# A change to a kernel

A Trainium2 kernel in Tile. Each change is traced through the code before it is run; then its result is given, and at the end why.

## The inputs

From the reference program:

~~~python
kernel_name = 'mk_sandwich_d2_jaxref_r8_b8f403'
~~~

The reference program's inputs, by name, type and shape:

~~~text
L0_attn_x: float32 [4, 1024, 128]
L0_attn_W_in: float32 [512, 128]
L0_attn_conv_w: float32 [256, 1, 3]
L0_attn_conv_b: float32 [256]
L0_attn_W_xproj: float32 [40, 256]
L0_attn_W_dt: float32 [256, 8]
L0_attn_b_dt: float32 [256]
L0_attn_A_log: float32 [256, 16]
L0_attn_D: float32 [256]
L0_attn_W_out: float32 [128, 256]
L0_ffn_gate_w: float32 [8, 128]
L0_ffn_W1: float32 [8, 128, 512]
L0_ffn_b1: float32 [8, 512]
L0_ffn_W2: float32 [8, 512, 128]
L0_ffn_b2: float32 [8, 128]
L0_ffn_sW1: float32 [128, 512]
L0_ffn_sb1: float32 [512]
L0_ffn_sW2: float32 [512, 128]
L0_ffn_sb2: float32 [128]
L1_attn_Wq: float32 [128, 512]
L1_attn_Wkv: float32 [128, 1024]
L1_attn_Wout: float32 [512, 128]
L1_attn_lambda_q1: float32 [32]
L1_attn_lambda_k1: float32 [32]
L1_attn_lambda_q2: float32 [32]
L1_attn_lambda_k2: float32 [32]
L1_attn_gamma: float32 [64]
L1_ffn_ln1_w: float32 [128]
L1_ffn_ln1_b: float32 [128]
L1_ffn_ln2_w: float32 [128]
L1_ffn_ln2_b: float32 [128]
L1_ffn_smha_sim: float32 [128, 8]
L1_ffn_smha_gates: float32 [8]
L1_ffn_q_proj: float32 [8, 128, 128]
L1_ffn_k_proj: float32 [8, 128, 128]
L1_ffn_v_proj: float32 [8, 128, 128]
L1_ffn_o_proj: float32 [8, 128, 128]
L1_ffn_moe_sim: float32 [128, 8]
L1_ffn_moe_gates: float32 [8]
L1_ffn_w1: float32 [8, 128, 128]
L1_ffn_w2: float32 [8, 128, 128]
~~~

## The kernel

This version passes the check below.

~~~python
import math
from contextlib import ExitStack
import concourse.bass as bass
import concourse.tile as tile
from concourse import mybir
from concourse._compat import with_exitstack
from concourse.masks import make_causal_mask, make_identity
F32 = mybir.dt.float32
AF = mybir.ActivationFunctionType
ALU = mybir.AluOpType
AX = mybir.AxisListType
PSUM = bass.MemoryType.PSUM
DRAM = bass.MemoryType.DRAM
P = 128
B, T, C = 4, 1024, 128
NB = T // P
HALF = 512
LN_EPS = 1e-5
NS, DTR, DE = 16, 8, 256
NPROJ = DTR + 2 * NS
E, FF = 8, 512
NK = FF // P
H, HD = 8, 32
LAMBDA_INIT = 0.8 - 0.6 * math.exp(-0.3 * 1)
RMS_EPS = 1e-8
LAG = 3
V_CW, V_CB, V_BDT, V_D, V_A = 0, 3, 4, 5, 6
NV = V_A + NS
def bc(ap, shape):
    return ap.unsqueeze(len(shape) - 1).to_broadcast(shape)
@with_exitstack
def model_kernel(ctx: ExitStack, tc: tile.TileContext, a: dict, out: bass.AP):
    nc = tc.nc
    const = ctx.enter_context(tc.tile_pool(name="const", bufs=1))
    small = ctx.enter_context(tc.tile_pool(name="small", bufs=3))
    x_d = a["x"].rearrange("b (n p) c -> b p n c", p=P)
    out_d = out.rearrange("b (n p) c -> b p n c", p=P)
    xs = [const.tile([P, NB, C], F32, name=f"x{b}") for b in range(B)]
    nc.sync.dma_start(xs[0], x_d[0])
    wa = tc.alloc_tile_pool(name="wa", bufs=1, side="right")
    def load(pool, name, shape, src, eng):
        t = pool.tile(shape, F32, name=name)
        eng.dma_start(t, src)
        return t
    vec = load(wa, "vec", [P, 2, NV], a["vec"].rearrange("(h p) v -> p h v", p=P), nc.scalar)
    w_in = load(wa, "w_in", [P, 2 * DE], a["w_in"], nc.scalar)
    w_x = load(wa, "w_x", [P, 2, NPROJ], a["w_x"].rearrange("(h p) r -> p h r", p=P), nc.scalar)
    w_dt = load(wa, "w_dt", [DTR, DE], a["w_dt"], nc.scalar)
    w_o = load(wa, "w_o", [P, 2, C], a["w_o"].rearrange("(h p) c -> p h c", p=P), nc.scalar)
    for b in range(1, B):
        nc.sync.dma_start(xs[b], x_d[b])
    gate_w = load(wa, "gate_w", [P, E], a["gate_w"], nc.sync)
    b1 = load(wa, "b1", [P, (E + 1) * NK], a["b1"], nc.sync)
    b2 = load(wa, "b2", [E + 1, C], a["b2"], nc.sync)
    w1 = wa.tile([P, E + 1, FF], F32, name="w1")
    w2 = wa.tile([P, E + 1, NK, C], F32, name="w2")
    nc.sync.dma_start(w1[:, 0:E, :], a["w1"].rearrange("e c f -> c e f"))
    nc.sync.dma_start(w1[:, E, :], a["sw1"])
    nc.sync.dma_start(w2[:, 0:E, :, :], a["w2"].rearrange("e (k p) c -> p e k c", p=P))
    nc.sync.dma_start(w2[:, E, :, :], a["sw2"].rearrange("(k p) c -> p k c", p=P))
    ident = const.tile([P, P], F32, name="ident")
    make_identity(nc, ident)
    eps = const.tile([P, 1], F32, name="eps")
    nc.vector.memset(eps, LN_EPS)
    before = const.tile([P, E, E], F32, name="before")
    nc.vector.memset(before, 0.0)
    for e in range(1, E):
        nc.vector.memset(before[:, e, 0:e], 1.0)
    sel = wa.tile([E + 1, E, P], F32, name="sel")
    nc.vector.tensor_copy(sel, bc(ident[0 : E + 1, 0:E], [E + 1, E, P]))
    def ln_stats(src, n):
        st = small.tile([P, NB, 6], F32, name="ln_st")
        mv = small.tile([P, NB, 2], F32, name="ln_mv")
        for i in range(n):
            nc.vector.bn_stats(st[:, i, :], src[:, i, :])
            nc.vector.bn_aggr(mv[:, i, :], st[:, i, :])
        sd = small.tile([P, NB], F32, name="ln_sd")
        nc.scalar.activation(sd[:, 0:n], mv[:, 0:n, 1], AF.Sqrt, bias=eps)
        rs = small.tile([P, NB], F32, name="ln_rs")
        nc.vector.reciprocal(rs[:, 0:n], sd[:, 0:n])
        return mv, rs
    def layernorm(dst, src, n):
        mv, rs = ln_stats(src, n)
        for i in range(n):
            nc.vector.tensor_scalar(
                dst[:, i, :], src[:, i, :], mv[:, i, 0:1], rs[:, i : i + 1], ALU.subtract, ALU.mult
            )
    def add_layernorm(dst, src, n, pool):
        y = pool.tile([P, n, C], F32, name="ln_y")
        layernorm(y, src, n)
        nc.vector.tensor_tensor(dst, dst, y, ALU.add)
    def transpose_blocks(dst, src, n, pool, tag):
        for g in range(0, n, 4):
            ps = pool.tile([P, HALF], F32, name="tr_ps", tag=tag)
            m = min(4, n - g)
            for i in range(m):
                nc.tensor.transpose(ps[:, i * P : (i + 1) * P], src[:, g + i, :], ident)
            nc.scalar.copy(dst[:, g * P : (g + m) * P], ps[:, 0 : m * P])
    def top2(dst, v, n, pool):
        shape = [P, n, E, E]
        other = v.unsqueeze(2).to_broadcast(shape)
        own = v.unsqueeze(3).to_broadcast(shape)
        gt = pool.tile(shape, F32, name="t2_gt")
        eq = pool.tile(shape, F32, name="t2_eq")
        nc.vector.tensor_tensor(gt, other, own, ALU.is_gt)
        nc.vector.tensor_tensor(eq, other, own, ALU.is_equal)
        nc.vector.tensor_tensor(eq, eq, before.unsqueeze(1).to_broadcast(shape), ALU.mult)
        nc.vector.tensor_tensor(gt, gt, eq, ALU.add)
        rank = pool.tile([P, n, E], F32, name="t2_rank")
        nc.vector.tensor_reduce(rank, gt, AX.X, ALU.add)
        nc.vector.tensor_single_scalar(dst, rank, 2.0, ALU.is_lt)
    def normalized(dst, w, n, pool):
        s = pool.tile([P, n], F32, name="nm_s")
        nc.vector.tensor_reduce(s, w, AX.X, ALU.add)
        r = pool.tile([P, n], F32, name="nm_r")
        nc.vector.reciprocal(r, s)
        nc.vector.tensor_tensor(dst, w, bc(r, [P, n, E]), ALU.mult)
    with ExitStack() as ph:
        p1 = ph.enter_context(tc.tile_pool(name="m1", bufs=1))
        p2 = ph.enter_context(tc.tile_pool(name="m2", bufs=2))
        ps = ph.enter_context(tc.tile_pool(name="m_ps", bufs=4, space=PSUM))
        ps_y = ph.enter_context(tc.tile_pool(name="m_psy", bufs=1, space=PSUM))
        dr = ph.enter_context(tc.tile_pool(name="m_dram", bufs=2, space=DRAM))
        neg_a = wa.tile([P, 2, NS], F32, name="neg_a")
        nc.scalar.activation(neg_a, vec[:, :, V_A : V_A + NS], AF.Exp)
        nc.vector.tensor_scalar_mul(neg_a, neg_a, -1.0)
        for b in range(B):
            xn = p1.tile([P, NB, C], F32, name="m_xn")
            layernorm(xn, xs[b], NB)
            xnT = p1.tile([P, T], F32, name="m_xnT")
            transpose_blocks(xnT, xn, NB, ps, "mps")
            u = p1.tile([P, 2, T + 2], F32, name="m_u")
            nc.gpsimd.memset(u[:, :, 0:1], 0.0)
            nc.gpsimd.memset(u[:, :, T + 1 : T + 2], 0.0)
            zs = p2.tile([P, 2, T], F32, name="m_zs")
            for j in range(4):
                for h in range(2):
                    cols = slice(h * HALF, (h + 1) * HALF)
                    pp = ps.tile([P, HALF], F32, name="m_pp", tag="mps")
                    nc.tensor.matmul(pp, w_in[:, j * P : (j + 1) * P], xnT[:, cols], start=True, stop=True)
                    if j < 2:
                        nc.vector.tensor_copy(u[:, j, 1 + h * HALF : 1 + (h + 1) * HALF], pp)
                    else:
                        nc.scalar.activation(zs[:, j - 2, cols], pp, AF.Silu)
            uc = p2.tile([P, 2, T], F32, name="m_uc")
            for j in range(2):
                cv = p2.tile([P, T], F32, name="m_cv", tag="m_tmp")
                nc.vector.tensor_scalar_mul(cv, u[:, j, 0:T], vec[:, j, V_CW : V_CW + 1])
                for k in range(1, 3):
                    nc.vector.scalar_tensor_tensor(
                        cv, u[:, j, k : k + T], vec[:, j, V_CW + k : V_CW + k + 1], cv, ALU.mult, ALU.add
                    )
                nc.scalar.activation(uc[:, j, :], cv, AF.Silu, bias=vec[:, j, V_CB : V_CB + 1])
            proj = p1.tile([NPROJ, T], F32, name="m_proj")
            for h in range(2):
                cols = slice(h * HALF, (h + 1) * HALF)
                pp = ps.tile([P, HALF], F32, name="m_pp", tag="mps")
                for j in range(2):
                    nc.tensor.matmul(pp[0:NPROJ, :], w_x[:, j, :], uc[:, j, cols], start=j == 0, stop=j == 1)
                nc.scalar.copy(proj[:, cols], pp[0:NPROJ, :])
            bc_d = dr.tile([NPROJ, T], F32, name="m_bcd")
            nc.sync.dma_start(bc_d, proj)
            delta = p2.tile([P, 2, T], F32, name="m_delta")
            du = p2.tile([P, 2, T], F32, name="m_du")
            for j in range(2):
                ex = p2.tile([P, T], F32, name="m_ex", tag="m_tmp")
                lg = p2.tile([P, T], F32, name="m_lg", tag="m_lg", bufs=1)
                bdt = vec[:, j, V_BDT : V_BDT + 1]
                for h in range(2):
                    cols = slice(h * HALF, (h + 1) * HALF)
                    pp = ps.tile([P, HALF], F32, name="m_pp", tag="mps")
                    nc.tensor.matmul(pp, w_dt[:, j * P : (j + 1) * P], proj[0:DTR, cols], start=True, stop=True)
                    nc.scalar.activation(ex[:, cols], pp, AF.Abs, bias=bdt)
                    nc.vector.tensor_scalar(delta[:, j, cols], pp, bdt, 0.0, ALU.add, ALU.max)
                nc.scalar.activation(ex, ex, AF.Exp, scale=-1.0)
                nc.scalar.activation(lg, ex, AF.Ln, bias=1.0)
                nc.vector.tensor_tensor(delta[:, j, :], delta[:, j, :], lg, ALU.add)
                nc.vector.tensor_scalar(lg, ex, 1.0, -1.0, ALU.add, ALU.add)
                nc.vector.tensor_tensor(ex, ex, lg, ALU.subtract)
                nc.vector.tensor_tensor(delta[:, j, :], delta[:, j, :], ex, ALU.add)
                nc.vector.tensor_tensor(du[:, j, :], delta[:, j, :], uc[:, j, :], ALU.mult)
            y_ps = [ps_y.tile([P, T], F32, name=f"m_y{j}") for j in range(2)]
            for n in range(NS):
                bt = p2.tile([P, T], F32, name="m_bt")
                nc.sync.dma_start(bt, bc_d[DTR + n, :].partition_broadcast(P))
                ct = p2.tile([P, T], F32, name="m_ct")
                nc.sync.dma_start(ct, bc_d[DTR + NS + n, :].partition_broadcast(P))
                for j in range(2):
                    da = p2.tile([P, T], F32, name="m_da")
                    nc.scalar.activation(da, delta[:, j, :], AF.Exp, scale=neg_a[:, j, n : n + 1])
                    hb = p2.tile([P, T], F32, name="m_hb")
                    nc.vector.tensor_tensor(hb, du[:, j, :], bt, ALU.mult)
                    hh = p2.tile([P, T], F32, name="m_hh")
                    nc.vector.tensor_tensor_scan(hh, da, hb, 0.0, ALU.mult, ALU.add)
                    nc.vector.tensor_tensor(hb, hh, ct, ALU.mult)
                    for h in range(2):
                        cols = slice(h * HALF, (h + 1) * HALF)
                        nc.tensor.matmul(y_ps[j][:, cols], ident, hb[:, cols], start=n == 0, stop=n == NS - 1)
            y = uc
            for j in range(2):
                nc.vector.scalar_tensor_tensor(
                    y[:, j, :], uc[:, j, :], vec[:, j, V_D : V_D + 1], y_ps[j], ALU.mult, ALU.add
                )
                nc.vector.tensor_tensor(y[:, j, :], y[:, j, :], zs[:, j, :], ALU.mult)
            for g in range(2):
                po = ps.tile([P, 4, C], F32, name="m_po", tag="mps")
                for i in range(4):
                    t0 = (g * 4 + i) * P
                    for j in range(2):
                        nc.tensor.matmul(po[:, i, :], y[:, j, t0 : t0 + P], w_o[:, j, :], start=j == 0, stop=j == 1)
                add_layernorm(xs[b][:, g * 4 : g * 4 + 4, :], po, 4, small)
    wb = ctx.enter_context(tc.tile_pool(name="wb", bufs=1, reuse_waits="tile"))
    w_q = load(wb, "w_q", [P, 2 * H * HD], a["w_q"], nc.sync)
    w_kv = load(wb, "w_kv", [P, 4 * H * HD], a["w_kv"], nc.sync)
    w_out = load(wb, "w_out", [P, 4, C], a["w_out"].rearrange("(k p) c -> p k c", p=P), nc.sync)
    lams = load(wb, "lams", [P, 4, HD], a["lams"].partition_broadcast(P).rearrange("p (k d) -> p k d", k=4), nc.sync)
    gam = load(wb, "gam", [P, 1], a["gam"].unsqueeze(1), nc.sync)
    lnw = load(wb, "lnw", [P, 4, C], a["lnw"].partition_broadcast(P).rearrange("p (k d) -> p k d", k=4), nc.sync)
    sims = load(wb, "sims", [P, 2 * E], a["sims"], nc.sync)
    gates = load(wb, "gates", [P, 2 * E], a["gates"].partition_broadcast(P), nc.sync)
    ew = {}
    for nm in ("q_proj", "k_proj", "v_proj", "o_proj", "e_w1", "e_w2"):
        ew[nm] = load(wb, nm, [P, E, P], a[nm].rearrange("e c h -> c e h"), nc.sync)
    def expert_bcast(combT, e, cols, pool, tag):
        k = combT.shape[0]
        bp = pool.tile([P, HALF], F32, name="eb_ps", tag=tag)
        nc.tensor.matmul(bp, sel[0:k, e, :], combT[:, cols], start=True, stop=True)
        return bp
    def comb_transpose(dst, src, k, pool, tag):
        for g in range(2):
            tp = pool.tile([P, HALF], F32, name="ct_ps", tag=tag)
            for i in range(4):
                nc.tensor.transpose(tp[0:k, i * P : (i + 1) * P], src[:, g * 4 + i, :], ident)
            nc.scalar.copy(dst[:, g * HALF : (g + 1) * HALF], tp[0:k, :])
    with ExitStack() as ph:
        p1 = ph.enter_context(tc.tile_pool(name="f1", bufs=1))
        p2 = ph.enter_context(tc.tile_pool(name="f2", bufs=2))
        p3 = ph.enter_context(tc.tile_pool(name="f3", bufs=3))
        ps_h = ph.enter_context(tc.tile_pool(name="f_psh", bufs=3, space=PSUM))
        ps_b = ph.enter_context(tc.tile_pool(name="f_psb", bufs=2, space=PSUM))
        ps_y = ph.enter_context(tc.tile_pool(name="f_psy", bufs=2, space=PSUM))
        ps_t = ph.enter_context(tc.tile_pool(name="f_pst", bufs=1, space=PSUM))
        for b in range(B):
            xn = p2.tile([P, NB, C], F32, name="f_xn")
            layernorm(xn, xs[b], NB)
            xnT = p2.tile([P, T], F32, name="f_xnT")
            transpose_blocks(xnT, xn, NB, ps_t, "fpt")
            lg = ps_t.tile([P, NB, E], F32, name="f_lg", tag="fpt")
            for i in range(NB):
                nc.tensor.matmul(lg[:, i, :], xnT[:, i * P : (i + 1) * P], gate_w, start=True, stop=True)
            mx = p1.tile([P, NB], F32, name="f_mx")
            nc.vector.tensor_reduce(mx, lg, AX.X, ALU.max)
            pr = p1.tile([P, NB, E], F32, name="f_pr")
            nc.vector.tensor_tensor(pr, lg, bc(mx, [P, NB, E]), ALU.subtract)
            nc.scalar.activation(pr, pr, AF.Exp)
            s2 = p1.tile([P, NB, E], F32, name="f_s2")
            top2(s2, pr, NB, p1)
            nc.vector.tensor_tensor(pr, pr, s2, ALU.mult)
            comb = p1.tile([P, NB, E + 1], F32, name="f_comb")
            nc.vector.memset(comb[:, :, E : E + 1], 1.0)
            normalized(comb[:, :, 0:E], pr, NB, p1)
            combT = p2.tile([E + 1, T], F32, name="f_combT")
            comb_transpose(combT, comb, E + 1, ps_t, "fpt")
            for h in range(2):
                cols = slice(h * HALF, (h + 1) * HALF)
                yp = ps_y.tile([P, HALF], F32, name="f_yp")
                nc.tensor.matmul(yp, b2, combT[:, cols], start=True, stop=False)
                def up(e):
                    ht = p3.tile([P, NK, HALF], F32, name="f_ht")
                    for k in range(NK):
                        hp = ps_h.tile([P, HALF], F32, name="f_hp")
                        nc.tensor.matmul(hp, w1[:, e, k * P : (k + 1) * P], xnT[:, cols], start=True, stop=True)
                        i = e * NK + k
                        nc.scalar.activation(ht[:, k, :], hp, AF.Gelu, bias=b1[:, i : i + 1])
                    if e < E:
                        bp = expert_bcast(combT, e, cols, ps_b, "fpb")
                        nc.vector.tensor_tensor(ht, ht, bp.unsqueeze(1).to_broadcast([P, NK, HALF]), ALU.mult)
                    return ht
                ht = up(0)
                for e in range(E + 1):
                    nxt = up(e + 1) if e < E else None
                    for k in range(NK):
                        nc.tensor.matmul(
                            yp, w2[:, e, k, :], ht[:, k, :], start=False, stop=e == E and k == NK - 1
                        )
                    ht = nxt
                yT = p2.tile([P, 4, P], F32, name="f_yT")
                nc.vector.tensor_copy(yT.rearrange("p a c -> p (a c)"), yp)
                tp = ps_t.tile([P, 4, C], F32, name="f_tp", tag="fpt")
                for i in range(4):
                    nc.tensor.transpose(tp[:, i, :], yT[:, i, :], ident)
                add_layernorm(xs[b][:, h * 4 : h * 4 + 4, :], tp, 4, small)
    wa.release()
    with ExitStack() as ph:
        p1 = ph.enter_context(tc.tile_pool(name="d1", bufs=1))
        p2 = ph.enter_context(tc.tile_pool(name="d2", bufs=2))
        dr = ph.enter_context(tc.tile_pool(name="d_dram", bufs=2, space=DRAM))
        ps_s = ph.enter_context(tc.tile_pool(name="d_pss", bufs=3, space=PSUM))
        ps_v = ph.enter_context(tc.tile_pool(name="d_psv", bufs=2, space=PSUM))
        lm = p1.tile([P, 2, HD], F32, name="d_lm")
        nc.vector.tensor_tensor(lm, lams[:, 0:4:2, :], lams[:, 1:4:2, :], ALU.mult)
        le = p1.tile([P, 2], F32, name="d_le")
        nc.vector.tensor_reduce(le, lm, AX.X, ALU.add)
        nc.scalar.activation(le, le, AF.Exp)
        nlam = p1.tile([P, 1], F32, name="d_nlam")
        nc.vector.tensor_tensor(nlam, le[:, 1:2], le[:, 0:1], ALU.subtract)
        nc.vector.tensor_scalar_add(nlam, nlam, -LAMBDA_INIT)
        for k in range(4):
            nc.vector.tensor_scalar(w_out[:, k, :], w_out[:, k, :], gam, 1.0 - LAMBDA_INIT, ALU.mult, ALU.mult)
        for b in range(B):
            xn = p1.tile([P, NB, C], F32, name="d_xn")
            layernorm(xn, xs[b], NB)
            xnT = p1.tile([P, T], F32, name="d_xnT")
            transpose_blocks(xnT, xn, NB, ps_v, "dpv")
            v = p1.tile([P, NB, 2 * H * HD], F32, name="d_v")
            for i in range(NB):
                pp = ps_v.tile([P, HALF], F32, name="d_pp", tag="dpv")
                nc.tensor.matmul(pp, xnT[:, i * P : (i + 1) * P], w_kv[:, 2 * H * HD :], start=True, stop=True)
                nc.scalar.copy(v[:, i, :], pp)
            oT = p1.tile([P, 4, T], F32, name="d_oT")
            ses = p1.tile([P, NB, H, 2], F32, name="d_ses", bufs=2)
            qk = {}
            def queries_keys(hp):
                for a in range(2):
                    q = p2.tile([P, T], F32, name="d_q", bufs=4)
                    k = p2.tile([P, HALF], F32, name="d_k", bufs=4)
                    qk[2 * hp + a] = q, k
                for w, sc, nm in ((w_q, HD**-0.5, "q"), (w_kv, 1.0, "k")):
                    st = p2.tile([P, T], F32, name=f"d_{nm}s", bufs=1)
                    for c in range(2):
                        cols = slice(c * HALF, (c + 1) * HALF)
                        pp = ps_v.tile([P, HALF], F32, name="d_pp", tag="dpv")
                        nc.tensor.matmul(pp, w[:, hp * P : (hp + 1) * P], xnT[:, cols], start=True, stop=True)
                        nc.vector.tensor_scalar_mul(st[:, cols], pp, sc)
                        if c == 0:
                            yield
                    fl = dr.tile([P, T], F32, name=f"d_{nm}f")
                    nc.sync.dma_start(fl, st)
                    for a in range(2):
                        q, k = qk[2 * hp + a]
                        for s in range(2):
                            src = slice((2 * a + s) * HD, (2 * a + s + 1) * HD)
                            for c in range(2):
                                g = slice((2 * s + c) * HD, (2 * s + c + 1) * HD)
                                if nm == "q":
                                    nc.sync.dma_start(q[g, :], fl[src, :])
                                else:
                                    nc.sync.dma_start(k[g, :], fl[src, c * HALF : (c + 1) * HALF])
                    yield
            class Unit:
                def __init__(self, h, qb, wT):
                    self.h, self.qb, self.wT = h, qb, wT
                    self.sp, self.pe = [], []
                    self.se = ses[:, qb, h, :]
                def products(self):
                    q, k = qk[self.h]
                    for s in range(2):
                        sp = ps_s.tile([P, T], F32, name="d_sp")
                        for c in range(2):
                            g = slice((2 * s + c) * HD, (2 * s + c + 1) * HD)
                            nc.tensor.matmul(
                                sp[:, c * HALF : (c + 1) * HALF],
                                q[g, self.qb * P : (self.qb + 1) * P],
                                k[g, :],
                                start=True,
                                stop=True,
                            )
                        self.sp.append(sp)
                def exponents(self, s):
                    m = small.tile([P, 1], F32, name="d_m", bufs=6)
                    nc.vector.tensor_reduce(m, self.sp[s], AX.X, ALU.max, negate=True)
                    pt = p2.tile([P, T], F32, name=f"d_pt{s}", tag=f"d_pt{s}", bufs=LAG + 2 - s)
                    nc.scalar.activation(pt, self.sp[s], AF.Exp, bias=m, accum_out=self.se[:, s : s + 1])
                    self.pe.append(pt)
                def factor(self):
                    self.cf = small.tile([P, 1], F32, name="d_cf", bufs=6)
                    nc.vector.reciprocal(self.cf, self.se[:, 1:2])
                    nc.vector.tensor_scalar(self.cf, self.cf, self.se[:, 0:1], nlam, ALU.mult, ALU.mult)
                def combined(self):
                    p, p_2 = self.pe
                    if self.h % 2 == 0:
                        nc.gpsimd.tensor_scalar_mul(p_2, p_2, self.cf)
                        nc.gpsimd.tensor_tensor(p, p, p_2, ALU.add)
                    else:
                        nc.vector.scalar_tensor_tensor(p, p_2, self.cf, p, ALU.mult, ALU.add)
                def turned(self):
                    a = self.h % 2
                    for c in range(2):
                        tp = ps_v.tile([P, 4, P], F32, name="d_tp", tag="dpv")
                        for i in range(4):
                            kb = c * 4 + i
                            nc.tensor.transpose(tp[:, i, :], self.pe[0][:, kb * P : (kb + 1) * P], ident)
                        dst = self.wT[:, c * 4 : c * 4 + 4, a, :]
                        if c == 1 and a == 0:
                            nc.vector.tensor_copy(dst, tp)
                        else:
                            nc.scalar.copy(dst, tp)
                def values(self):
                    hp = self.h // 2
                    if self.h % 2 == 0:
                        return
                    op = ps_v.tile([P, P], F32, name="d_op", tag="dpv")
                    for kb in range(NB):
                        for a in range(2):
                            h = 2 * hp + a
                            nc.tensor.matmul(
                                op[a * 64 : (a + 1) * 64, :],
                                v[:, kb, h * 64 : (h + 1) * 64],
                                self.wT[:, kb, a, :],
                                start=kb == 0,
                                stop=kb == NB - 1,
                            )
                    nc.vector.tensor_copy(oT[:, hp, self.qb * P : (self.qb + 1) * P], op)
            for _ in queries_keys(0):
                pass
            with tc.manual_schedule():
                units = []
                for hp in range(H // 2):
                    prep = queries_keys(hp + 1) if hp < H // 2 - 1 else iter(())
                    for qb in range(NB):
                        wT = p2.tile([P, NB, 2, P], F32, name="d_wT")
                        for a in range(2):
                            u = Unit(2 * hp + a, qb, wT)
                            units.append(u)
                            u.products()
                            u.exponents(0)
                            if len(units) > 1:
                                units[-2].factor()
                            u.exponents(1)
                            if len(units) > 1:
                                units[-2].combined()
                            if len(units) > LAG + 1:
                                units[-LAG - 2].values()
                            if len(units) > LAG:
                                units[-LAG - 1].turned()
                            next(prep, None)
                units[-1].factor()
                units[-1].combined()
                units[-LAG - 1].values()
                for u in units[-LAG:]:
                    u.turned()
                    u.values()
            r1 = p1.tile([P, NB, H], F32, name="d_r1")
            nc.vector.reciprocal(r1, ses[:, :, :, 0])
            at = p2.tile([P, NB, H, 2 * HD], F32, name="d_at", bufs=1)
            ss = p1.tile([P, NB, H], F32, name="d_ss")
            for i in range(NB):
                tp = ps_v.tile([P, H, 2 * HD], F32, name="d_tp2", tag="dpv")
                for j in range(4):
                    nc.tensor.transpose(tp[:, 2 * j : 2 * j + 2, :].rearrange("p a c -> p (a c)"), oT[:, j, i * P : (i + 1) * P], ident)
                nc.vector.tensor_tensor(at[:, i, :, :], tp, bc(r1[:, i, :], [P, H, 2 * HD]), ALU.mult)
                sq = p2.tile([P, H, 2 * HD], F32, name="d_sq", tag="d_pt1", bufs=LAG + 1)
                nc.scalar.activation(sq, at[:, i, :, :], AF.Square)
                nc.vector.tensor_reduce(ss[:, i, :], sq, AX.X, ALU.add)
            nc.scalar.activation(ss, ss, AF.Sqrt, scale=1.0 / (2 * HD))
            nc.vector.tensor_scalar_add(ss, ss, RMS_EPS)
            rn = p1.tile([P, NB, H], F32, name="d_rn")
            nc.vector.reciprocal(rn, ss)
            aT = oT
            for i in range(NB):
                nc.vector.tensor_tensor(at[:, i, :, :], at[:, i, :, :], bc(rn[:, i, :], [P, H, 2 * HD]), ALU.mult)
                tp = ps_v.tile([P, 4, P], F32, name="d_tp3", tag="dpv")
                for j in range(4):
                    nc.tensor.transpose(tp[:, j, :], at[:, i, 2 * j : 2 * j + 2, :].rearrange("p a c -> p (a c)"), ident)
                nc.scalar.copy(aT[:, :, i * P : (i + 1) * P], tp)
            for g in range(2):
                po = ps_v.tile([P, 4, C], F32, name="d_po", tag="dpv")
                for i in range(4):
                    t0 = (g * 4 + i) * P
                    for j in range(4):
                        nc.tensor.matmul(po[:, i, :], aT[:, j, t0 : t0 + P], w_out[:, j, :], start=j == 0, stop=j == 3)
                add_layernorm(xs[b][:, g * 4 : g * 4 + 4, :], po, 4, small)
    with ExitStack() as ph:
        p1 = ph.enter_context(tc.tile_pool(name="r1", bufs=1))
        p2 = ph.enter_context(tc.tile_pool(name="r2", bufs=2))
        ps = ph.enter_context(tc.tile_pool(name="r_ps", bufs=4, space=PSUM))
        ps_2 = ph.enter_context(tc.tile_pool(name="r_ps2", bufs=2, space=PSUM))
        causal = p1.tile([P, P], F32, name="causal")
        make_causal_mask(nc, causal, mask_val=-3.0e38)
        ones = p1.tile([P, P], F32, name="ones")
        nc.vector.memset(ones, 1.0)
        sq = p1.tile([P, 2 * E], F32, name="r_sq")
        nc.vector.tensor_tensor(sq, sims, sims, ALU.mult)
        cs = ps.tile([P, 2 * E], F32, name="r_cs", tag="rps")
        nc.tensor.matmul(cs, ones, sq, start=True, stop=True)
        nc.scalar.activation(sq, cs, AF.Sqrt)
        nc.vector.tensor_scalar_max(sq, sq, 1e-12)
        rq = p1.tile([P, 2 * E], F32, name="r_rq")
        nc.vector.reciprocal(rq, sq)
        simn = p1.tile([P, 2 * E], F32, name="r_simn")
        nc.vector.tensor_tensor(simn, sims, rq, ALU.mult)
        nc.scalar.activation(gates, gates, AF.Sigmoid)
        sel4 = p1.tile([P, E, P], F32, name="sel4")
        for g in range(4):
            rows = slice(g * 32, (g + 1) * 32)
            nc.vector.tensor_copy(sel4[rows, :, :], bc(ident[rows, g * 32 : g * 32 + E], [32, E, P]))
        def spread_rows(w, nm):
            wT = p1.tile([P, T], F32, name=nm)
            for g in range(2):
                tp = ps.tile([P, HALF], F32, name="r_tw", tag="rps")
                for i in range(4):
                    nc.tensor.transpose(tp[:, i * P : (i + 1) * P], w[:, g * 4 + i, :, :].rearrange("p a c -> p (a c)"), ident)
                nc.scalar.copy(wT[:, g * HALF : (g + 1) * HALF], tp)
            return wT
        def spread(wT, e, h):
            out = ps_2.tile([P, 2, HALF], F32, name="r_bp", tag="rps2")
            for j in range(2):
                g = (e % 4 + j) * 32
                nc.tensor.matmul(
                    out[:, j, :],
                    sel4[g : g + 32, e + j, :],
                    wT[g : g + 32, h * HALF : (h + 1) * HALF],
                    start=True,
                    stop=True,
                )
            return out
        def weighted(src, wT, h):
            t = p2.tile([P, E, HALF], F32, name="r_ws")
            for e in range(0, E, 2):
                bp = spread(wT, e, h)
                nc.vector.tensor_tensor(
                    t[:, e : e + 2, :], bp, src.unsqueeze(1).to_broadcast([P, 2, HALF]), ALU.mult
                )
            return t
        def affine(t, k):
            for o, op in ((0, ALU.mult), (1, ALU.add)):
                w = lnw[:, k + o, :].unsqueeze(1).to_broadcast([P, NB, C])
                nc.vector.tensor_tensor(t, t, w, op)
        def gating(rw, nT, n, k):
            sq = p1.tile([P, NB, C], F32, name="g_sq")
            nc.scalar.activation(sq, n, AF.Square)
            nn = p1.tile([P, NB], F32, name="g_nn")
            nc.vector.tensor_reduce(nn, sq, AX.X, ALU.add)
            nc.scalar.activation(nn, nn, AF.Sqrt)
            nc.vector.tensor_scalar_max(nn, nn, 1e-12)
            rn = p1.tile([P, NB], F32, name="g_rn")
            nc.vector.reciprocal(rn, nn)
            lp = ps.tile([P, NB, E], F32, name="g_lp", tag="rps")
            for i in range(NB):
                nc.tensor.matmul(lp[:, i, :], nT[:, i * P : (i + 1) * P], simn[:, k * E : (k + 1) * E], start=True, stop=True)
            l = p1.tile([P, NB, E], F32, name="g_l")
            nc.vector.tensor_tensor(l, lp, bc(rn, [P, NB, E]), ALU.mult)
            nc.vector.tensor_tensor(l, l, gates[:, k * E : (k + 1) * E].unsqueeze(1).to_broadcast([P, NB, E]), ALU.subtract)
            on = p1.tile([P, NB, E], F32, name="g_on")
            nc.vector.tensor_single_scalar(on, l, 0.0, ALU.is_gt)
            no = p1.tile([P, NB], F32, name="g_no")
            nc.vector.tensor_reduce(no, on, AX.X, ALU.max)
            nc.vector.tensor_single_scalar(no, no, 0.0, ALU.is_equal)
            t2 = p1.tile([P, NB, E], F32, name="g_t2")
            top2(t2, l, NB, p1)
            nc.vector.tensor_tensor(t2, t2, bc(no, [P, NB, E]), ALU.mult)
            nc.vector.tensor_tensor(on, on, t2, ALU.max)
            nc.vector.tensor_scalar_max(l, l, 0.0)
            nc.scalar.activation(l, l, AF.Exp)
            nc.vector.tensor_tensor(l, l, on, ALU.mult)
            normalized(l, l, NB, p1)
            nc.gpsimd.memset(rw, 0.0)
            nc.gpsimd.tensor_copy(rw[:, :, :, 0:E], l.unsqueeze(2).to_broadcast([P, NB, 4, E]))
        SC = P**-0.5
        for b in range(B):
            xin = p1.tile([P, NB, C], F32, name="r_xin", bufs=2)
            layernorm(xin, xs[b], NB)
            n1 = p1.tile([P, NB, C], F32, name="r_n", bufs=2)
            layernorm(n1, xin, NB)
            affine(n1, 0)
            nT = p1.tile([P, T], F32, name="r_nT", bufs=2)
            transpose_blocks(nT, n1, NB, ps, "rps")
            rw = p1.tile([P, NB, 4, 32], F32, name="r_rw")
            gating(rw, nT, n1, 0)
            wT = spread_rows(rw, "r_wT")
            qkv = {nm: p1.tile([P, T], F32, name=f"r_{nm}") for nm in ("q_proj", "k_proj", "v_proj")}
            for h in range(2):
                cols = slice(h * HALF, (h + 1) * HALF)
                ns = weighted(nT[:, cols], wT, h)
                for nm in ("q_proj", "k_proj", "v_proj"):
                    pp = ps.tile([P, HALF], F32, name="r_pp", tag="rps")
                    for e in range(E):
                        nc.tensor.matmul(pp, ew[nm][:, e, :], ns[:, e, :], start=e == 0, stop=e == E - 1)
                    nc.scalar.copy(qkv[nm][:, cols], pp)
            q, k = qkv["q_proj"], qkv["k_proj"]
            v = p1.tile([P, NB * P], F32, name="r_v", bufs=2)
            transpose_blocks(v, qkv["v_proj"].rearrange("p (n c) -> p n c", c=P), NB, ps, "rps")
            hs = p1.tile([P, NB, C], F32, name="r_hs", bufs=2)
            se = p1.tile([P, NB], F32, name="r_se")
            ri = p1.tile([P, NB], F32, name="r_ri")
            for h in range(2):
                pT = p1.tile([P, NB, 4, P], F32, name="r_pT")
                for qb in range(h * 4, h * 4 + 4):
                    nk = (qb + 1) * P
                    sp = ps_2.tile([P, T], F32, name="r_sp", tag="rps2")
                    for c in range(0, nk, HALF):
                        cols = slice(c, min(c + HALF, nk))
                        nc.tensor.matmul(sp[:, cols], q[:, qb * P : nk], k[:, cols], start=True, stop=True)
                    nc.vector.tensor_tensor(sp[:, qb * P : nk], sp[:, qb * P : nk], causal, ALU.add)
                    m = small.tile([P, 1], F32, name="r_m")
                    nc.vector.tensor_reduce(m, sp[:, 0:nk], AX.X, ALU.max)
                    nc.vector.tensor_scalar_mul(m, m, -SC)
                    pt = p2.tile([P, T], F32, name="r_pt")
                    nc.scalar.activation(pt[:, 0:nk], sp[:, 0:nk], AF.Exp, bias=m, scale=SC, accum_out=se[:, qb : qb + 1])
                    tp = ps_2.tile([P, NB, P], F32, name="r_tp", tag="rps2")
                    for kb in range(qb + 1):
                        nc.tensor.transpose(tp[:, kb, :], pt[:, kb * P : (kb + 1) * P], ident)
                    nc.scalar.copy(pT[:, 0 : qb + 1, qb - h * 4, :], tp[:, 0 : qb + 1, :])
                op = ps.tile([P, 4, P], F32, name="r_op", tag="rps")
                for kb in range(h * 4 + 4):
                    lo = max(0, kb - h * 4)
                    nc.tensor.matmul(
                        op[:, lo:, :], v[:, kb * P : (kb + 1) * P], pT[:, kb, lo:, :], start=kb == 0, stop=kb == h * 4 + 3
                    )
                oT = p1.tile([P, HALF], F32, name="r_oT")
                nc.scalar.copy(oT, op.rearrange("p a c -> p (a c)"))
                nc.vector.reciprocal(ri[:, h * 4 : h * 4 + 4], se[:, h * 4 : h * 4 + 4])
                as_ = weighted(oT, wT, h)
                for i in range(4):
                    po = ps.tile([P, C], F32, name="r_po", tag="rps")
                    for e in range(E):
                        nc.tensor.matmul(po, as_[:, e, i * P : (i + 1) * P], ew["o_proj"][:, e, :], start=e == 0, stop=e == E - 1)
                    n = h * 4 + i
                    nc.vector.scalar_tensor_tensor(hs[:, n, :], po, ri[:, n : n + 1], xin[:, n, :], ALU.mult, ALU.add)
            n2 = p1.tile([P, NB, C], F32, name="r_n", bufs=2)
            layernorm(n2, hs, NB)
            affine(n2, 2)
            nT = p1.tile([P, T], F32, name="r_nT", bufs=2)
            transpose_blocks(nT, n2, NB, ps, "rps")
            rw2 = p1.tile([P, NB, 4, 32], F32, name="r_rw")
            gating(rw2, nT, n2, 1)
            wT = spread_rows(rw2, "r_wT2")
            for h in range(2):
                cols = slice(h * HALF, (h + 1) * HALF)
                yp = ps.tile([P, HALF], F32, name="r_yp", tag="rps")
                def up(e):
                    it = p2.tile([P, 2, HALF], F32, name="r_it")
                    for j in range(2):
                        ip = ps.tile([P, HALF], F32, name="r_ip", tag="rps")
                        nc.tensor.matmul(ip, ew["e_w1"][:, e + j, :], nT[:, cols], start=True, stop=True)
                        nc.scalar.activation(it[:, j, :], ip, AF.Gelu)
                    nc.vector.tensor_tensor(it, it, spread(wT, e, h), ALU.mult)
                    return it
                it = up(0)
                for e in range(0, E, 2):
                    nxt = up(e + 2) if e < E - 2 else None
                    for j in range(2):
                        nc.tensor.matmul(yp, ew["e_w2"][:, e + j, :], it[:, j, :], start=e + j == 0, stop=e + j == E - 1)
                    it = nxt
                yT = p2.tile([P, 4, P], F32, name="r_yT")
                nc.vector.tensor_copy(yT.rearrange("p a c -> p (a c)"), yp)
                tp = ps.tile([P, 4, C], F32, name="r_tp2", tag="rps")
                for i in range(4):
                    nc.tensor.transpose(tp[:, i, :], yT[:, i, :], ident)
                blk = slice(h * 4, h * 4 + 4)
                nc.vector.tensor_tensor(hs[:, blk, :], hs[:, blk, :], tp, ALU.add)
                add_layernorm(xs[b][:, blk, :], hs[:, blk, :], 4, small)
                nc.sync.dma_start(out_d[b, :, blk, :], xs[b][:, blk, :])
def kernel(**inputs):
    import numpy as np
    import concourse.bacc as bacc
    from concourse.bass_utils import run_bass_kernel_spmd as run
    def L0(n):
        return np.asarray(inputs["L0_" + n])
    def L1(n):
        return np.asarray(inputs["L1_" + n])
    w_x = L0("attn_W_xproj")
    nb = 2 * NS
    arrays = {
        "x": L0("attn_x"),
        "w_in": L0("attn_W_in").T,
        "vec": np.concatenate(
            [
                L0("attn_conv_w")[:, 0, :],
                L0("attn_conv_b")[:, None],
                L0("attn_b_dt")[:, None],
                L0("attn_D")[:, None],
                L0("attn_A_log"),
            ],
            axis=1,
        ),
        "w_x": np.concatenate([w_x[nb:], w_x[:nb]], axis=0).T,
        "w_dt": L0("attn_W_dt").T,
        "w_o": L0("attn_W_out").T,
        "gate_w": L0("ffn_gate_w").T,
        "w1": L0("ffn_W1"),
        "sw1": L0("ffn_sW1"),
        "b1": np.concatenate([L0("ffn_b1"), L0("ffn_sb1")[None]], axis=0).reshape(-1, P).T,
        "w2": L0("ffn_W2"),
        "sw2": L0("ffn_sW2"),
        "b2": np.concatenate([L0("ffn_b2"), L0("ffn_sb2")[None]], axis=0),
        "w_q": L1("attn_Wq"),
        "w_kv": L1("attn_Wkv"),
        "w_out": L1("attn_Wout"),
        "lams": np.concatenate([L1("attn_lambda_" + n) for n in ("q1", "k1", "q2", "k2")]),
        "gam": np.concatenate([L1("attn_gamma")] * 2),
        "lnw": np.concatenate([L1("ffn_" + n) for n in ("ln1_w", "ln1_b", "ln2_w", "ln2_b")]),
        "sims": np.concatenate([L1("ffn_smha_sim"), L1("ffn_moe_sim")], axis=1),
        "gates": np.concatenate([L1("ffn_smha_gates"), L1("ffn_moe_gates")]),
        "q_proj": L1("ffn_q_proj"),
        "k_proj": L1("ffn_k_proj"),
        "v_proj": L1("ffn_v_proj"),
        "o_proj": L1("ffn_o_proj"),
        "e_w1": L1("ffn_w1"),
        "e_w2": L1("ffn_w2"),
    }
    arrays = {n: np.ascontiguousarray(v) for n, v in arrays.items()}
    nc = bacc.Bacc("TRN2", target_bir_lowering=False, num_devices=1)
    args = {
        n: nc.dram_tensor(f"in_{n}_dram", v.shape, mybir.dt.from_np(v.dtype), kind="ExternalInput").ap()
        for n, v in arrays.items()
    }
    res = nc.dram_tensor("out_dram", (B, T, C), F32, kind="ExternalOutput").ap()
    with tile.TileContext(nc) as tc:
        model_kernel(tc, args, res)
    r = run(nc, [{f"in_{n}_dram": v for n, v in arrays.items()}], core_ids=[0])
    return r.results[0]["out_dram"]
~~~

## The check

Each version is built for the chip and then run in the instruction-level simulator with its race detector on. The run must end, and the outputs must be finite and agree with the reference within bounds. A version can fail by a data race, a semaphore race, a deadlock, NaN or inf, wrong values, a read of memory that it has not written, or a refusal by the build. The simulator fills memory that was never written with NaN and refuses most reads of bytes that still belong to an earlier tile. Tile gives a tile its slot at its first write; tiles of one tag take their slots in the order in which the code first writes them, while other ready work may be reordered; a deadlock over slots is found when the kernel is built. The race detector takes semaphore waits and drains, with what follows from them, as order. Queue order serves between TensorE's matmuls and transposes, except in the row-tile case below; on another engine it does not order a compute instruction's write after an earlier compute instruction's read, whatever the distance. It also counts as data races, when nothing orders them, two engines on one PSUM bank and 32-partition quadrant, reads included; two matmuls from different row tiles of one tiling mode into one bank and quadrant; and two Pool instructions in which different Q7 cores both read or both write the same 16 partitions, the cores being counted from each operand's start partition. A wait on an engine's compute instruction covers its earlier compute instructions. Most reads of SBUF or PSUM bytes last written under another tensor's name are refused, padding included.

## Change 1, to the kernel above

~~~diff
--- before.py
+++ after.py
@@ -473,7 +473,8 @@
     with ExitStack() as ph:
         p1 = ph.enter_context(tc.tile_pool(name="r1", bufs=1))
         p2 = ph.enter_context(tc.tile_pool(name="r2", bufs=2))
-        ps = ph.enter_context(tc.tile_pool(name="r_ps", bufs=4, space=PSUM))
+        ps = ph.enter_context(tc.tile_pool(name="r_ps", bufs=3, space=PSUM))
+        ps_y = ph.enter_context(tc.tile_pool(name="r_psy", bufs=1, space=PSUM))
         ps_2 = ph.enter_context(tc.tile_pool(name="r_ps2", bufs=2, space=PSUM))
         causal = p1.tile([P, P], F32, name="causal")
         make_causal_mask(nc, causal, mask_val=-3.0e38)
@@ -495,7 +496,7 @@
             rows = slice(g * 32, (g + 1) * 32)
             nc.vector.tensor_copy(sel4[rows, :, :], bc(ident[rows, g * 32 : g * 32 + E], [32, E, P]))
         def spread_rows(w, nm):
-            wT = p1.tile([P, T], F32, name=nm)
+            wT = p1.tile([P, T], F32, name=nm, bufs=2)
             for g in range(2):
                 tp = ps.tile([P, HALF], F32, name="r_tw", tag="rps")
                 for i in range(4):
@@ -514,20 +515,20 @@
                     stop=True,
                 )
             return out
-        def weighted(src, wT, h):
-            t = p2.tile([P, E, HALF], F32, name="r_ws")
+        def weighted(src, wT, h, nm):
+            ts = [p1.tile([P, 4, HALF], F32, name=nm, bufs=2) for _ in range(2)]
             for e in range(0, E, 2):
                 bp = spread(wT, e, h)
                 nc.vector.tensor_tensor(
-                    t[:, e : e + 2, :], bp, src.unsqueeze(1).to_broadcast([P, 2, HALF]), ALU.mult
+                    ts[e // 4][:, e % 4 : e % 4 + 2, :], bp, src.unsqueeze(1).to_broadcast([P, 2, HALF]), ALU.mult
                 )
-            return t
+            return ts
         def affine(t, k):
             for o, op in ((0, ALU.mult), (1, ALU.add)):
                 w = lnw[:, k + o, :].unsqueeze(1).to_broadcast([P, NB, C])
                 nc.vector.tensor_tensor(t, t, w, op)
         def gating(rw, nT, n, k):
-            sq = p1.tile([P, NB, C], F32, name="g_sq")
+            sq = p2.tile([P, NB, C], F32, name="g_sq", tag="r_pt")
             nc.scalar.activation(sq, n, AF.Square)
             nn = p1.tile([P, NB], F32, name="g_nn")
             nc.vector.tensor_reduce(nn, sq, AX.X, ALU.add)
@@ -557,30 +558,37 @@
             nc.gpsimd.memset(rw, 0.0)
             nc.gpsimd.tensor_copy(rw[:, :, :, 0:E], l.unsqueeze(2).to_broadcast([P, NB, 4, E]))
         SC = P**-0.5
-        for b in range(B):
+        def batch(b):
             xin = p1.tile([P, NB, C], F32, name="r_xin", bufs=2)
             layernorm(xin, xs[b], NB)
+            yield 6
             n1 = p1.tile([P, NB, C], F32, name="r_n", bufs=2)
             layernorm(n1, xin, NB)
             affine(n1, 0)
+            yield 6
             nT = p1.tile([P, T], F32, name="r_nT", bufs=2)
             transpose_blocks(nT, n1, NB, ps, "rps")
-            rw = p1.tile([P, NB, 4, 32], F32, name="r_rw")
+            yield 3
+            rw = p2.tile([P, NB, 4, 32], F32, name="r_rw", tag="r_pt")
             gating(rw, nT, n1, 0)
             wT = spread_rows(rw, "r_wT")
-            qkv = {nm: p1.tile([P, T], F32, name=f"r_{nm}") for nm in ("q_proj", "k_proj", "v_proj")}
+            yield 11
+            qkv = {nm: p1.tile([P, T], F32, name=f"r_{nm}", bufs=1 if nm == "v_proj" else 2) for nm in ("q_proj", "k_proj", "v_proj")}
             for h in range(2):
                 cols = slice(h * HALF, (h + 1) * HALF)
-                ns = weighted(nT[:, cols], wT, h)
+                ns = weighted(nT[:, cols], wT, h, "r_ns")
+                yield 3
                 for nm in ("q_proj", "k_proj", "v_proj"):
                     pp = ps.tile([P, HALF], F32, name="r_pp", tag="rps")
                     for e in range(E):
-                        nc.tensor.matmul(pp, ew[nm][:, e, :], ns[:, e, :], start=e == 0, stop=e == E - 1)
+                        nc.tensor.matmul(pp, ew[nm][:, e, :], ns[e // 4][:, e % 4, :], start=e == 0, stop=e == E - 1)
                     nc.scalar.copy(qkv[nm][:, cols], pp)
+                    yield 7
             q, k = qkv["q_proj"], qkv["k_proj"]
             v = p1.tile([P, NB * P], F32, name="r_v", bufs=2)
             transpose_blocks(v, qkv["v_proj"].rearrange("p (n c) -> p n c", c=P), NB, ps, "rps")
-            hs = p1.tile([P, NB, C], F32, name="r_hs", bufs=2)
+            yield 2
+            hs = xin
             se = p1.tile([P, NB], F32, name="r_se")
             ri = p1.tile([P, NB], F32, name="r_ri")
             for h in range(2):
@@ -601,6 +609,7 @@
                     for kb in range(qb + 1):
                         nc.tensor.transpose(tp[:, kb, :], pt[:, kb * P : (kb + 1) * P], ident)
                     nc.scalar.copy(pT[:, 0 : qb + 1, qb - h * 4, :], tp[:, 0 : qb + 1, :])
+                    yield 3 + qb * 0.5
                 op = ps.tile([P, 4, P], F32, name="r_op", tag="rps")
                 for kb in range(h * 4 + 4):
                     lo = max(0, kb - h * 4)
@@ -610,24 +619,30 @@
                 oT = p1.tile([P, HALF], F32, name="r_oT")
                 nc.scalar.copy(oT, op.rearrange("p a c -> p (a c)"))
                 nc.vector.reciprocal(ri[:, h * 4 : h * 4 + 4], se[:, h * 4 : h * 4 + 4])
-                as_ = weighted(oT, wT, h)
+                yield 5
+                as_ = weighted(oT, wT, h, "r_as")
+                yield 3
                 for i in range(4):
                     po = ps.tile([P, C], F32, name="r_po", tag="rps")
                     for e in range(E):
-                        nc.tensor.matmul(po, as_[:, e, i * P : (i + 1) * P], ew["o_proj"][:, e, :], start=e == 0, stop=e == E - 1)
+                        nc.tensor.matmul(po, as_[e // 4][:, e % 4, i * P : (i + 1) * P], ew["o_proj"][:, e, :], start=e == 0, stop=e == E - 1)
                     n = h * 4 + i
                     nc.vector.scalar_tensor_tensor(hs[:, n, :], po, ri[:, n : n + 1], xin[:, n, :], ALU.mult, ALU.add)
+                    yield 2.5
             n2 = p1.tile([P, NB, C], F32, name="r_n", bufs=2)
             layernorm(n2, hs, NB)
             affine(n2, 2)
+            yield 6
             nT = p1.tile([P, T], F32, name="r_nT", bufs=2)
             transpose_blocks(nT, n2, NB, ps, "rps")
-            rw2 = p1.tile([P, NB, 4, 32], F32, name="r_rw")
+            yield 3
+            rw2 = p2.tile([P, NB, 4, 32], F32, name="r_rw", tag="r_pt")
             gating(rw2, nT, n2, 1)
             wT = spread_rows(rw2, "r_wT2")
+            yield 11
             for h in range(2):
                 cols = slice(h * HALF, (h + 1) * HALF)
-                yp = ps.tile([P, HALF], F32, name="r_yp", tag="rps")
+                yp = ps_y.tile([P, HALF], F32, name="r_yp")
                 def up(e):
                     it = p2.tile([P, 2, HALF], F32, name="r_it")
                     for j in range(2):
@@ -642,7 +657,8 @@
                     for j in range(2):
                         nc.tensor.matmul(yp, ew["e_w2"][:, e + j, :], it[:, j, :], start=e + j == 0, stop=e + j == E - 1)
                     it = nxt
-                yT = p2.tile([P, 4, P], F32, name="r_yT")
+                    yield 4
+                yT = p1.tile([P, 4, P], F32, name="r_yT")
                 nc.vector.tensor_copy(yT.rearrange("p a c -> p (a c)"), yp)
                 tp = ps.tile([P, 4, C], F32, name="r_tp2", tag="rps")
                 for i in range(4):
@@ -651,6 +667,19 @@
                 nc.vector.tensor_tensor(hs[:, blk, :], hs[:, blk, :], tp, ALU.add)
                 add_layernorm(xs[b][:, blk, :], hs[:, blk, :], 4, small)
                 nc.sync.dma_start(out_d[b, :, blk, :], xs[b][:, blk, :])
+                yield 4
+        LEAD = 60
+        waiting = list(range(B))
+        streams = [[0.0, batch(waiting.pop(0))], [float(LEAD), batch(waiting.pop(0))]]
+        while streams:
+            st = min(streams, key=lambda x: x[0])
+            took = next(st[1], None)
+            if took is not None:
+                st[0] += took
+            elif waiting:
+                st[1] = batch(waiting.pop(0))
+            else:
+                streams.remove(st)
 def kernel(**inputs):
     import numpy as np
     import concourse.bacc as bacc
~~~

### Trace

1. The diff, in order.
   - `r_ps` drops from 4 to 3 banks, and `r_psy` is new with one bank.
   - `spread_rows` gives `r_wT` and `r_wT2` two slots each.
   - `weighted` returns two `[P, 4, HALF]` tiles under `r_ns` or `r_as`, replacing one `[P, E, HALF]` tile.
   - `g_sq` and `r_rw` move to p2's tag `r_pt`.
   - The batch loop becomes a generator `batch(b)` with yields. q and k get two slots, `hs = xin`, `yp` moves to `ps_y`, and `r_yT` moves to p1.
   - A driver interleaves two generators with a lead of 60.

2. PSUM: is the space exceeded? `rps` tiles are at most 512 fp32, which is one bank, so 3 slots take 3 banks. `r_yp` takes 1. The `rps2` tiles `r_bp`, `r_sp` and `r_tp` are 4 KiB, two banks each, and two slots take 4. The sum is 8, which is exactly all of PSUM.

3. SBUF is near the limit, so it is summed in bytes per partition, with small tiles rounded to 32.
   - const: 4×4096 + 512 + 32 + 256 = 17184. small: 3×(192+64+32+32+2048+32) + 384 = 7584. wb: 2048+4096+2048+512+32+2048+64+64+24576 = 35488. Together 60256.
   - r1: setup tiles 5312; `r_wT`/`r_wT2` 16384; `r_ns` 16384; `r_as` 16384; gating leftovers 5280; `r_xin`, `r_n`, `r_nT` 24576; q and k 16384; `r_v_proj` 4096; `r_v` 8192; se and ri 64; `r_pT` 16384; `r_oT` 2048; `r_yT` 2048. Sum 133536.
   - r2: `r_pt` 8192 and `r_it` 8192, so 16384.
   - Total 210176. The Trainium skill's SBUF page puts usable space near 208 KiB, or 212992, leaving about 2.8 KB. The untouched first phase gives a second measure: const and small 24768, m1 20512, m2 118784, wa 46400, in all 210464. That fits in the passing kernel and is larger, so this total is inside what the build accepts.

4. Does `pt`, with no tag argument, share `r_pt` with `g_sq` and `r_rw`? The four `x{b}` tiles are all live at once in a pool with bufs=1, so an untagged tile goes by its name. All three are 1024 fp32, so the slot does not grow.

5. The driver's clock decides code order. Segment starts within a batch:
   - xin 0, n1 6, nT 12, gating 15.
   - h=0: `weighted` 26, q 29, k 36, v 43. h=1: 50, 53, 60, 67. The transpose of v is at 74.
   - Attention h=0: query blocks 76, 79, 82.5, 86.5; `op` 91; `r_as` 96; `po` 99 to 106.5. h=1: 109, 114, 119.5, 125.5; `op` 132; `r_as` 137; `po` 140 to 147.5.
   - n2 150, nT2 156, gating 159. Last layer h=0: 170, 174, 178, 182, 186; h=1: 190 to 206. The end is 210.
   
   Batches therefore start at 0, 60, 210 and 270.

6. Can a tile's first write wait on a reader that comes later in code? First the one-slot tags, batch 0 against batch 1.
   - `r_v_proj`: 43–74 against 103–134.
   - `r_se`: 76–132 against 136–192.
   - `r_ri`: written 91, last read 147.5; the next first write is at 151.
   - `r_pT`: 76–91 and 109–132; the next begins at 136.
   - `r_oT`: 91–96 and 132–137; the next begins at 151.
   - `r_yp`: 170–186 and 190–206; the next begins at 230.
   
   The narrowest gap is 3.5 units, and all are disjoint. Batches 1 and 2 are 150 apart, with `r_ri` ending at 207.5 against 301 and `r_se` at 192 against 286. Batches 2 and 3 repeat the offset of 60.

7. Two-slot tags.
   - `r_xin` lives 0–206, 60–266 and 210–416: at most two.
   - `r_n`: n2 of batch 1 at 210–219 overlaps n1 of batch 2 at 216–225; the next is at 276. Two.
   - `r_nT`: 216–258 (batch 1, second) overlaps 222–260 (batch 2, first). Batch 0's second ended at 198. Two.
   - `r_wT`: 15–137, 75–197, then 225. q: 29–125.5, 89–185.5, then 239. `r_v`: 74–132, 134–192.
   - `r_ns` takes both slots per call: 26–43, 50–67, then 86. `r_as`: 96–106.5, 137–147.5, then 156.
   - `r_it`: at 170 `up(0)` and `up(2)` are live; at 174 `up(4)` follows the matmuls of `up(0)`. Batch 1 starts at 230. Two.
   
   Every slot's earlier readers precede the new first write in code order, so the oldest pending instruction can always proceed. No slot cycle appears.

8. Tiles confined to one segment: `g_sq`, `r_rw` and `pt` do not cross a yield. In gating, `g_sq` is written first and `rw` later by `nc.gpsimd.memset(rw, 0.0)`, and `spread_rows` reads `rw` before the yield. `rps` tiles (`pp`, `op`, `po`, `tw`, `ip`) are evacuated before their yield, so three slots serve them. `op` is copied to `oT` before `yield 5`.

9. Stale bytes: `rw` is wholly zeroed before its partial copy, and `g_sq` is wholly written. `pt` is written on `0:nk`, and its transposes read blocks up to `qb`, exactly that range. `ts[0]` is filled by e=0,2 and `ts[1]` by e=4,6; the indices `[e // 4][:, e % 4]` read each once filled.

10. Does `hs = xin` destroy an input? `scalar_tensor_tensor(hs[:, n, :], po, ri..., xin[:, n, :])` reads and writes the same block element for element. n1 was taken at 6, and no other block is touched. There is one PSUM tensor input, `po`, which is legal on VectorE.

11. Does `yp`, left open across yields, lose its sum? The skill's PSUM page says a starting matmul clears bits over its own bank and quadrants only. `r_psy` owns its bank, and interleaved groups use others, so the accumulation survives.

12. Closures: `up` captures nT, wT, h and cols of its own generator frame, not shared ones. `ps_y` is rebound in this phase before `batch` runs. When a generator ends, `next` returns None and the stream takes the next batch; batches 0 to 3 all run. Row tiles in `spread` still go to separate banks, one per j.

13. Weighing: no step leaves a fault. The riskiest access is batch 1's first write of `ri` in its one slot, closed by batch 0's last `po` at 147.5 before 151. The tight SBUF total is second, covered by the larger first phase. The forecast is a pass.

Verdict before the run: it passes the check (chance of passing: 90 in 100).

### Result

The version passed the check. It also gave the right result on a Trainium2 chip.

## Why change 1 passed

A near version deadlocked:

~~~text
DeadlockException: Deadlock detected!
Tile r_se_17101 (needed by I-17111, InstActivation from kernel.py::608) is waiting for a slot of tag 'r_se' (without tag= or offset=, a tile's tag is its name) of pool 'r1' (bufs=1); all of that tag's slots are held by r_se_16841.
If the tiles on a line above must be live at the same time, raise bufs= for their tag or give some of them another tag.
  line 740, in kernel: with tile.TileContext(nc) as tc:
~~~

From that version to this one (the hunks that bear on the fault; 4 others are left out):

~~~diff
--- before.py
+++ after.py
@@ -671,5 +669,5 @@
                 nc.sync.dma_start(out_d[b, :, blk, :], xs[b][:, blk, :])
                 yield 4
-        LEAD = 48
+        LEAD = 60
         waiting = list(range(B))
         streams = [[0.0, batch(waiting.pop(0))], [float(LEAD), batch(waiting.pop(0))]]
~~~

The easiest break is a one-slot tile, such as `se = p1.tile([P, NB], F32, name="r_se")`, now that two batches interleave. By the yields, a batch first writes `r_se` 76 units in and last reads it, in `nc.vector.reciprocal(ri[...], se[...])`, at 132. `LEAD = 60` puts the second batch's first write at 136. The old tile's readers come earlier in the code, so the slot is freed.

The near version had `LEAD = 48`. Four of its hunks are not printed; if they leave the sums of the yields as they are here, the first write falls at 124, before the read at 132. The message names that tag, `bufs=1`, the holder and the waiting `InstActivation`.

The cycle itself is not printed, but likely runs so. The second batch's `r_tp` needs the blocked exponential. The first batch's `r_sp` for `qb` 7, at 125.5, shares tag `rps2` and is written later in code order, so it waits behind that `r_tp`. The reciprocal at 132 needs that `qb` 7 exponential, and it alone would free the slot.

The rule, that tiles of one tag are first written in code order and a tile waits for its slot, comes from the check's terms and the message, not a skill page. At 48, `r_pT` (124 against 132) and `r_ri` (139 against 147.5) overlap too.

The trace in hindsight. The forecast was right. Step 6 decided it: it sets `r_se` 76–132 against 136–192, the tag of the near version's message, and finds every one-slot gap positive, the narrowest 3.5 units for `r_ri` (147.5 against 151). Recounting the yields gives the same clock, and the byte sums in step 3 and the bank sum in step 2 also come out as written. The result settles the tight SBUF total of 210176 bytes, `hs = xin`, and `yp` held open across yields, both in the check and on the chip.

To carry over. When loop iterations are interleaved by generators with a lead, compute from the yields when each one-slot tile is first written and last read. The next iteration's first write should come after that last read in code order, or the tag needs more `bufs`: where the read waits behind work that needs the write, the kernel deadlocks when it is built.
